# A change to a kernel

A Trainium2 kernel in raw Bass. Each change is traced through the code before it is run; then its result is given, and at the end why.

## The inputs

The reference program's inputs, by name, type and shape:

~~~text
dense_ctx: float32 [1024, 16]
ids: int32 [1024, 39]
tbl_0: float32 [125000, 16]
tbl_1: float32 [125000, 16]
tbl_2: float32 [12500, 16]
tbl_3: float32 [1000, 16]
tbl_4: float32 [1250, 16]
tbl_5: float32 [12500, 16]
tbl_6: float32 [12500, 16]
tbl_7: float32 [12500, 16]
tbl_8: float32 [1000, 16]
tbl_9: float32 [125000, 16]
tbl_10: float32 [125000, 16]
tbl_11: float32 [12500, 16]
tbl_12: float32 [1000, 16]
tbl_13: float32 [1250, 16]
tbl_14: float32 [1000, 16]
tbl_15: float32 [12500, 16]
tbl_16: float32 [1250, 16]
tbl_17: float32 [12500, 16]
tbl_18: float32 [125000, 16]
tbl_19: float32 [1000, 16]
tbl_20: float32 [1000, 16]
tbl_21: float32 [125000, 16]
tbl_22: float32 [1250, 16]
tbl_23: float32 [1000, 16]
tbl_24: float32 [1000, 16]
tbl_25: float32 [125000, 16]
tbl_26: float32 [1000, 16]
tbl_27: float32 [12500, 16]
tbl_28: float32 [1000, 16]
tbl_29: float32 [1000, 16]
tbl_30: float32 [125000, 16]
tbl_31: float32 [1000, 16]
tbl_32: float32 [1000, 16]
tbl_33: float32 [12500, 16]
tbl_34: float32 [12500, 16]
tbl_35: float32 [12500, 16]
tbl_36: float32 [1250, 16]
tbl_37: float32 [12500, 16]
tbl_38: float32 [1000, 16]
W_top1: float32 [272, 512]
b_top1: float32 [512]
W_top2: float32 [512, 256]
b_top2: float32 [256]
W_top3: float32 [256, 1]
L0_rec_W0: float32 [1521, 128]
L0_rec_W1: float32 [2496, 128]
L0_rec_W2: float32 [2496, 128]
L0_rec_b0: float32 [128]
L0_rec_b1: float32 [128]
L0_rec_b2: float32 [128]
~~~

## The kernel

This version passes the check below.

~~~python
from contextlib import ExitStack
import numpy as np
import concourse.bass as bass
from concourse import mybir
FP32 = mybir.dt.float32
FP32R = mybir.dt.float32r
BF16 = mybir.dt.bfloat16
ALU = mybir.AluOpType
ACT = mybir.ActivationFunctionType
B, F, D = 1024, 39, 16
L, H = 128, 64
BT = 128
NBT = B // BT
N = 512
DQ = N // BT
CPB = D // DQ
NCHUNK = NBT * CPB
SHIFTS = F // 2 + 1
SPT = 128 // F
R0 = SPT * F
T0 = -(-SHIFTS // SPT)
R0_LAST = (SHIFTS - (T0 - 1) * SPT) * F
T1 = -(-F // 2)
XPAIRS = T1 // 2
G0 = T0 // 2 + 1
GROUPS = 2 * XPAIRS + G0
SELS = G0
QUADS = XPAIRS // 2
SPLIT = (1, 3, 5, 7, 8)
WHOLE_RING = 7
SPLIT_RING = 4
GROUPS_WHOLE = GROUPS - 2 * len(SPLIT)
WAITING = 2
PIECES = 3
KS = PIECES * F
K_TOP = 272
M_TOP1 = 512
M_TOP2 = 256
DENSE = 16
COL_H0, COL_D0, COL_H1, COL_D1, COL_B2 = range(5)
COL_BT1 = 5
COL_BT2 = COL_BT1 + M_TOP1 // 128
COL_W3 = COL_BT2 + M_TOP2 // 128
COLS = COL_W3 + M_TOP2 // 128
ADDS = CPB - 1
EVACUATE0_AT = 3
TURN_AT = 6
L0_AT = (3, 4, 7, 9)
N_CONST = 10
def layer0_tiles(g):
    return [T0 - 1] if g == 0 else [2 * g - 2, 2 * g - 1]
def build(nc, dense_t, ids, tables, w0_fwd, w0_rev, w1, w2,
          wt1, wt2, columns, sel0, ident, x_dram, out):
    with ExitStack() as ctx:
        def sb(name, shape, dt=FP32):
            return ctx.enter_context(nc.sbuf_tensor(name, shape, dt))
        def psum(name, shape, dt=FP32):
            return ctx.enter_context(nc.psum_tensor(name, shape, dt))
        def sem(name):
            return ctx.enter_context(nc.semaphore(name))
        idx = sb("idx", [BT, F], mybir.dt.int32)
        emb = sb("emb", [BT, F * D])
        pieces = sb("pieces", [BT, PIECES, F * D], BF16)
        xs = sb("xs", [128, D * BT], BF16)
        w0_sb = sb("w0_sb", [R0, T0, L])
        w1_sb = sb("w1_sb", [128, T1, L])
        w2_sb = sb("w2_sb", [128, T1, L])
        whigh = sb("whigh", [128, 2, len(SPLIT), 2, L], FP32R)
        wlow = sb("wlow", [128, 2, len(SPLIT), 2, L], FP32R)
        sel0_sb = sb("sel0_sb", [KS, T0 + 1, R0], BF16)
        ident_sb = sb("ident_sb", [128, 128], BF16)
        cols_sb = sb("cols_sb", [128, COLS])
        wt1_sb = sb("wt1_sb", [128, 2, M_TOP1])
        wt1d_sb = sb("wt1d_sb", [DENSE, M_TOP1])
        wt2_sb = xs[:, :].bitcast(FP32).rearrange("p (c m) -> p c m", m=M_TOP2)
        dense_sb = sb("dense_sb", [DENSE, B])
        xdup = sb("xdup", [R0, N])
        xb = sb("xb", [128, T1, N])
        h1 = sb("h1", [128, N])
        h2 = sb("h2", [128, N])
        z = sb("z", [128, WHOLE_RING, 2, N])
        zfull = sb("zfull", [128, WAITING, 2, N])
        zhigh = sb("zhigh", [128, SPLIT_RING, 2, N], FP32R)
        zlow = sb("zlow", [128, SPLIT_RING, 2, N], FP32R)
        w0r_sb = zfull[0:R0, 0, :, :].rearrange("p a n -> p (a n)")[:, 0:T0 * L].rearrange("p (t l) -> p t l", l=L)
        dir01 = sb("dir01", [128, 2, N])
        dir2 = sb("dir2", [128, 2, N])
        sum01 = sb("sum01", [128, N])
        sum2 = sb("sum2", [128, N])
        half = sb("half", [128, 2, N // 2])
        feat = sb("feat", [128, 2, B])
        t1 = z[:, 0:2, :, :].rearrange("p a b n -> p (a b) n")
        t2 = z[:, 2, :, :]
        y_sb = xb[0:1, 0:2, :].rearrange("p a n -> p (a n)")
        acc0 = psum("acc0", [128, N])
        acc1 = psum("acc1", [128, N])
        acc2 = psum("acc2", [128, N])
        turned = psum("turned", [128, 2 * N], BF16)
        selp = psum("selp", [128, 2, 2, N])
        const_in = sem("const_in")
        w0_in = sem("w0_in")
        w0_zeroed = sem("w0_zeroed")
        w0_ready = sem("w0_ready")
        idx_in = sem("idx_in")
        gather_turns = sem("gather_turns")
        gathered = sem("gathered")
        split = sem("split")
        turned_ready = sem("turned_ready")
        xs_ready = sem("xs_ready")
        sel_ready = sem("sel_ready")
        xdup_ready = sem("xdup_ready")
        x_stored = sem("x_stored")
        spread_turns = sem("spread_turns")
        xb_in = [sem(f"xb_in{i}") for i in range(QUADS)]
        pad_zeroed = sem("pad_zeroed")
        z_ready = sem("z_ready")
        full_ready = sem("full_ready")
        high_ready = sem("high_ready")
        low_ready = sem("low_ready")
        w_split = sem("w_split")
        multiplied = sem("multiplied")
        h_ready = [sem(f"h{i + 1}_ready") for i in range(2)]
        dir_ready = [sem(f"dir{i}_ready") for i in range(3)]
        sum01_done = sem("sum01_done")
        sum2_done = sem("sum2_done")
        folded = sem("folded")
        late_in = sem("late_in")
        top_acc = sem("top_acc")
        top_act = sem("top_act")
        y_ready = sem("y_ready")
        y_out = sem("y_out")
        block = ctx.enter_context(nc.Block())
        def zi(s, phase, g, last=False):
            off = {"L1": 0, "L0": XPAIRS, "L2": XPAIRS if last else XPAIRS + G0}[phase]
            return G0 + GROUPS * s + off + g
        kinds = [False] * G0
        for s_ in range(NCHUNK):
            layer12_kinds = [g in SPLIT for g in range(XPAIRS)]
            kinds += layer12_kinds + ([] if s_ == NCHUNK - 1 else [False] * G0) + layer12_kinds
        rank = [sum(k == kinds[i] for k in kinds[:i]) for i in range(len(kinds))]
        place = {(kinds[i], rank[i]): i for i in range(len(kinds))}
        class Group:
            def __init__(self, s, q, phase, g, last=False, first=False):
                ref = s if isinstance(s, int) else CPB + q
                i = g if first else zi(ref, phase, g, last)
                self.split = kinds[i]
                ring = SPLIT_RING if self.split else WHOLE_RING
                self.slot = rank[i] % ring
                self.wait_slot = rank[i] % WAITING
                before = place.get((self.split, rank[i] - ring), -1)
                lap = 0 if isinstance(s, int) else s - ref
                per = kinds[G0:G0 + GROUPS].count(self.split)
                self.count = i + 1 + GROUPS * lap
                self.kind_count = rank[i] + 1 + per * lap
                self.free = before + 1 + GROUPS * lap
                self.wait_free = self.kind_count - WAITING
        assert CPB * GROUPS_WHOLE % WHOLE_RING == 0 and CPB * 2 * len(SPLIT) % SPLIT_RING == 0
        def wait_past(eng, sem, n):
            if not isinstance(n, int) or n > 0:
                eng.wait_ge(sem, n)
        def steps(eng, body):
            for q in range(CPB):
                body(0, q, False)
            with eng.Fori(1, NBT - 1) as bt:
                for q in range(CPB):
                    body(bt, q, False)
            for q in range(CPB):
                body(NBT - 1, q, q == CPB - 1)
        def dir_freed(bt, q):
            return ADDS * bt + (q - 1 if q < 2 else 1)
        def more(bt):
            return not isinstance(bt, int) or bt < NBT - 1
        @block.sync
        def _(sp):
            def load_idx(bt):
                sp.dma_start(idx[:, :], ids[bass.ds(bt * BT, BT), :]).then_inc(idx_in, 16)
            load_idx(0)
            body = (T0 - 1) * R0
            sp.dma_start(w0_sb[:, 0:T0 - 1, :], w0_fwd[0:body, :].rearrange("(t p) l -> p t l", p=R0)).then_inc(w0_in, 16)
            sp.dma_start(w0_sb[0:R0_LAST, T0 - 1, :], w0_fwd[body:body + R0_LAST, :]).then_inc(w0_in, 16)
            sp.wait_ge(w0_zeroed, 1)
            sp.dma_start(w0r_sb[F:R0, 0, :], w0_rev[F:R0, :]).then_inc(w0_in, 16)
            sp.dma_start(w0r_sb[:, 1:T0 - 1, :], w0_rev[R0:body, :].rearrange("(t p) l -> p t l", p=R0)).then_inc(w0_in, 16)
            sp.dma_start(w0r_sb[0:R0_LAST, T0 - 1, :], w0_rev[body:body + R0_LAST, :]).then_inc(w0_in, 16)
            def prefetch(bt):
                sp.wait_ge(gathered, 16 * F * (bt + 1))
                load_idx(bt + 1)
            def store_x(c, q):
                sp.wait_ge(xdup_ready, c + 1)
                sp.dma_start(x_dram[q % 2, :, :], xdup[0:F, :]).then_inc(x_stored, 16)
            def spread_x(c, q, k, used=None):
                if k == 0:
                    sp.wait_ge(x_stored, 16 * (c + 1))
                    sp.sem_inc(spread_turns)
                if used:
                    sp.wait_ge(full_ready if used.split else z_ready, used.kind_count)
                for odd in range(2):
                    tiles = 4 - (odd and k == QUADS - 1)
                    src = x_dram[q % 2, 8 * k + odd:8 * k + odd + 2 * tiles - 1:2, :]
                    sp.dma_start(xb[odd * H:(odd + 1) * H, 4 * k:4 * k + tiles, :],
                                 src.unsqueeze(0).broadcast_to([H, tiles, N])).then_inc(xb_in[k], 16)
            def step(bt, q, last):
                s = bt * CPB + q
                if q == 0 and more(bt):
                    prefetch(bt)
                if not last:
                    store_x(s + 1, q + 1)
                    for k in range(QUADS):
                        spread_x(s + 1, q + 1, k, used=Group(s, q, "L2", 2 * k + 1))
            store_x(0, 0)
            for k in range(QUADS):
                spread_x(0, 0, k)
            steps(sp, step)
            sp.wait_ge(sel_ready, SELS * NCHUNK)
            sp.dma_start(wt2_sb, wt2.rearrange("(c p) m -> p c m", p=128)).then_inc(late_in, 16)
            sp.wait_ge(y_ready, 2)
            sp.dma_start(out, y_sb[:, :]).then_inc(y_out, 16)
            sp.wait_ge(y_out, 16)
        @block.gpsimd
        def _(pool):
            def gather(bt, f0, f1):
                if f0 == 0:
                    pool.wait_ge(idx_in, 16 * (bt + 1))
                    wait_past(pool, split, 4 * bt)
                    if not isinstance(bt, int):
                        pool.sem_inc(gather_turns)
                for f in range(f0, f1):
                    pool.indirect_dma_start(
                        out=emb[:, f * D:(f + 1) * D], out_offset=None, in_=tables[f],
                        in_offset=bass.IndirectOffsetOnAxis(ap=idx[:, f:f + 1], axis=0),
                    ).then_inc(gathered, 16)
            def add_chunk(total, direct, bt, q, done):
                if q > 1:
                    pool.wait_ge(done, ADDS * bt + q - 1)
                pool.tensor_tensor(total[:, :], direct[:, 0, :] if q == 1 else total[:, :], direct[:, q % 2, :],
                                   ALU.add).then_inc(done, 1)
            def step(bt, q, last):
                s = bt * CPB + q
                if q < 2 and more(bt):
                    gather(bt + 1, *((0, F // 2) if q == 0 else (F // 2, F)))
                if q == 0:
                    return
                if q == 1:
                    wait_past(pool, folded, 4 * bt)
                pool.wait_ge(dir_ready[0], s + 1)
                pool.wait_ge(dir_ready[1], s + 1)
                add_chunk(sum01, dir01, bt, q, sum01_done)
                pool.wait_ge(dir_ready[2], s + 1)
                add_chunk(sum2, dir2, bt, q, sum2_done)
                if q == CPB - 1:
                    for i, (total, done) in enumerate(((sum01, sum01_done), (sum2, sum2_done))):
                        pool.wait_ge(done, ADDS * (bt + 1))
                        pool.tensor_tensor(half[:, i, :], total[:, 0:N // 2], total[:, N // 2:N], ALU.add).then_inc(folded, 1)
                    for i in range(2):
                        pool.wait_ge(folded, 1)
                        pool.wait_ge(folded, 4 * bt + 1 + i)
                        pool.tensor_tensor(feat[:, i, bass.ds(bt * BT, BT)], half[:, i, 0:BT], half[:, i, BT:2 * BT],
                                           ALU.add).then_inc(folded, 1)
            gather(0, 0, F)
            steps(pool, step)
        @block.scalar
        def _(act):
            def load(dst, src):
                act.dma_start(dst, src).then_inc(const_in, 16)
            load(ident_sb[:, :], ident)
            load(sel0_sb[:, :, :], sel0)
            load(dense_sb[:, :], dense_t)
            load(cols_sb[:, :], columns)
            body = (T1 - 1) * 128
            for dst, src in ((w1_sb, w1), (w2_sb, w2)):
                load(dst[:, 0:T1 - 1, :], src[0:body, :].rearrange("(t p) l -> p t l", p=128))
                load(dst[0:H, T1 - 1, :], src[body:body + H, :])
            load(wt1_sb[:, :, :], wt1[0:256, :].rearrange("(c p) m -> p c m", p=128))
            load(wt1d_sb[:, :], wt1[256:K_TOP, :])
            act.wait_ge(const_in, 16 * N_CONST)
            def turn_copy(bt, hf):
                act.wait_ge(turned_ready, 2 * bt + hf + 1)
                act.activation(xs[0:KS, hf * 2 * N:(hf + 1) * 2 * N], turned[0:KS, :], ACT.Copy).then_inc(xs_ready, 1)
            def dup_copy(c):
                act.wait_ge(sel_ready, SELS * c + 1)
                wait_past(act, x_stored, 16 * c)
                act.activation(xdup[:, :], selp[0:R0, 0, 0, :], ACT.Copy).then_inc(xdup_ready, 1)
            def high_part(grp):
                act.wait_ge(full_ready, grp.kind_count)
                wait_past(act, multiplied, grp.free)
                act.activation(zhigh[:, grp.slot, :, :], zfull[:, grp.wait_slot, :, :], ACT.Copy).then_inc(high_ready, 1)
            def relu(dst, src, col, rows=slice(0, 128)):
                return act.activation(dst, src, ACT.Relu, bias=cols_sb[rows, col:col + 1])
            def evacuate0(s, nxt, first=False):
                act.wait_ge(multiplied, G0 if first else zi(s, "L0", G0 - 1) + 1)
                for p in (0, H):
                    relu(h1[p:p + H, :], acc0[0:H, :], COL_H0, slice(0, H)).then_inc(h_ready[0], 1)
                wait_past(act, sum01_done, dir_freed(*nxt))
                relu(dir01[0:H, nxt[1] % 2, :], acc0[H:128, :], COL_D0, slice(H, 128)).then_inc(dir_ready[0], 1)
            def evacuate1(s, q):
                act.wait_ge(multiplied, zi(s, "L1", XPAIRS - 1) + 1)
                for p in (0, H):
                    relu(h2[p:p + H, :], acc1[0:H, :], COL_H1, slice(0, H)).then_inc(h_ready[1], 1)
                relu(dir01[H:128, q % 2, :], acc1[H:128, :], COL_D1, slice(H, 128)).then_inc(dir_ready[1], 1)
            def evacuate2(bt, s, q, last):
                act.wait_ge(multiplied, zi(s, "L2", XPAIRS - 1, last) + 1)
                wait_past(act, sum2_done, dir_freed(bt, q))
                relu(dir2[:, q % 2, :], acc2[:, :], COL_B2).then_inc(dir_ready[2], 1)
            turn_copy(0, 0)
            turn_copy(0, 1)
            dup_copy(0)
            evacuate0(-1, (0, 0), first=True)
            def step(bt, q, last):
                s = bt * CPB + q
                for g in range(XPAIRS):
                    if g in SPLIT:
                        high_part(Group(s, q, "L1", g, last))
                    if g == 5 and not last:
                        dup_copy(s + 1)
                evacuate1(s, q)
                for g in range(XPAIRS):
                    if g in SPLIT:
                        high_part(Group(s, q, "L2", g, last))
                    if g == EVACUATE0_AT and not last:
                        evacuate0(s, (bt, q + 1) if q < CPB - 1 else (bt + 1, 0))
                    if g == TURN_AT and q >= 2 and more(bt):
                        turn_copy(bt + 1, q - 2)
                evacuate2(bt, s, q, last)
            steps(act, step)
            na = 0
            for nh in range(B // N):
                for m in range(M_TOP1 // 128):
                    na += 1
                    act.wait_ge(top_acc, na)
                    act.activation(t1[:, m, :], [acc0, acc1, acc2][m % 3][:, :], ACT.Relu,
                                   bias=cols_sb[:, COL_BT1 + m:COL_BT1 + m + 1]).then_inc(top_act, 1)
                for m in range(M_TOP2 // 128):
                    na += 1
                    act.wait_ge(top_acc, na)
                    act.activation(t2[:, m, :], selp[:, 0, m, :], ACT.Relu,
                                   bias=cols_sb[:, COL_BT2 + m:COL_BT2 + m + 1]).then_inc(top_act, 1)
                na += 1
                act.wait_ge(top_acc, na)
                act.activation(y_sb[:, nh * N:(nh + 1) * N], selp[0:1, 1, 0, :], ACT.Copy).then_inc(y_ready, 1)
        @block.vector
        def _(dve):
            dve.memset(w0r_sb[:, 0, :], 0.0).then_inc(w0_zeroed, 1)
            dve.memset(xb[H:128, T1 - 1, :], 0.0).then_inc(pad_zeroed, 1)
            dve.wait_ge(w0_in, 16 * 5)
            dve.wait_ge(w0_zeroed, 1)
            dve.tensor_tensor(w0_sb[:, 0:T0 - 1, :], w0_sb[:, 0:T0 - 1, :], w0r_sb[:, 0:T0 - 1, :], ALU.add).then_inc(w0_ready, 1)
            dve.tensor_tensor(w0_sb[0:R0_LAST, T0 - 1, :], w0_sb[0:R0_LAST, T0 - 1, :], w0r_sb[0:R0_LAST, T0 - 1, :],
                              ALU.add).then_inc(w0_ready, 1)
            def split_step(bt, i, first=False):
                if i == 0:
                    dve.wait_ge(gathered, 16 * F * (bt + 1))
                    if not first:
                        dve.wait_ge(turned_ready, 2 * bt)
                else:
                    dve.wait_ge(split, 4 * bt + i)
                if i == 0:
                    ins = dve.tensor_copy(pieces[:, 0, :], emb[:, :])
                elif i == 1:
                    ins = dve.tensor_tensor(emb[:, :], emb[:, :], pieces[:, 0, :], ALU.subtract)
                elif i == 2:
                    ins = dve.tensor_copy(pieces[:, 1, :], emb[:, :])
                else:
                    ins = dve.tensor_tensor(pieces[:, 2, :], emb[:, :], pieces[:, 1, :], ALU.subtract)
                ins.then_inc(split, 1)
            def z0(c, g, grp):
                wait_past(dve, multiplied, grp.free)
                dve.wait_ge(sel_ready, SELS * c + g + 1)
                if g == 0:
                    dve.wait_ge(xdup_ready, c + 1)
                    dve.tensor_tensor(z[0:R0_LAST, grp.slot, 0, :], selp[0:R0_LAST, 0, 1, :], xdup[0:R0_LAST, :],
                                      ALU.mult).then_inc(z_ready, 1)
                else:
                    dve.tensor_tensor(z[0:R0, grp.slot, :, :], selp[0:R0, g % 2, :, :],
                                      xdup[:, :].unsqueeze(1).broadcast_to([R0, 2, N]), ALU.mult).then_inc(z_ready, 1)
            def z12(h, g, grp):
                if grp.split:
                    wait_past(dve, low_ready, grp.wait_free)
                    dst, ready = zfull[:, grp.wait_slot, :, :], full_ready
                else:
                    wait_past(dve, multiplied, grp.free)
                    dst, ready = z[:, grp.slot, :, :], z_ready
                dve.tensor_tensor(dst, xb[:, 2 * g:2 * g + 2, :], h[:, :].unsqueeze(1).broadcast_to([128, 2, N]),
                                  ALU.mult).then_inc(ready, 1)
            def low_part(grp):
                dve.wait_ge(high_ready, grp.kind_count)
                wait_past(dve, multiplied, grp.free)
                dve.tensor_tensor(zlow[:, grp.slot, :, :], zfull[:, grp.wait_slot, :, :],
                                  zhigh[:, grp.slot, :, :].bitcast(FP32), ALU.subtract).then_inc(low_ready, 1)
            def products(h, s, q, phase, last):
                waiting = None
                for g in range(XPAIRS):
                    if phase == "L1" and g % 2 == 0:
                        dve.wait_ge(xb_in[g // 2], 32 * (s + 1))
                    grp = Group(s, q, phase, g, last)
                    z12(h, g, grp)
                    if waiting:
                        low_part(waiting)
                    waiting = grp if grp.split else None
                assert waiting is None
            dve.wait_ge(const_in, 16 * N_CONST)
            dve.wait_ge(pad_zeroed, 1)
            for layer, w in enumerate((w1_sb, w2_sb)):
                for i, g in enumerate(SPLIT):
                    dve.tensor_copy(whigh[:, layer, i, :, :], w[:, 2 * g:2 * g + 2, :]).then_inc(w_split, 1)
                for i, g in enumerate(SPLIT):
                    dve.wait_ge(w_split, (2 * layer + 1) * len(SPLIT))
                    dve.tensor_tensor(wlow[:, layer, i, :, :], w[:, 2 * g:2 * g + 2, :],
                                      whigh[:, layer, i, :, :].bitcast(FP32), ALU.subtract).then_inc(w_split, 1)
            for i in range(4):
                split_step(0, i, first=True)
            for g in range(G0):
                z0(0, g, Group(0, 0, "L0", g, first=True))
            def step(bt, q, last):
                s = bt * CPB + q
                dve.wait_ge(h_ready[0], 2 * (s + 1))
                products(h1, s, q, "L1", last)
                if q == 2 and more(bt):
                    for i in range(4):
                        split_step(bt + 1, i)
                if not last:
                    for g in range(G0):
                        z0(s + 1, g, Group(s, q, "L0", g))
                dve.wait_ge(h_ready[1], 2 * (s + 1))
                products(h2, s, q, "L2", last)
            steps(dve, step)
        @block.tensor
        def _(pe):
            pe.wait_ge(const_in, 16 * N_CONST)
            def turn(bt, hf):
                pe.wait_ge(split, 4 * (bt + 1))
                wait_past(pe, xs_ready, 2 * bt + hf)
                pv = pieces[:, :, :].rearrange("p a (f d) -> p d (a f)", d=D)
                for k in range(D // 2):
                    last = pe.transpose(turned[0:KS, k * BT:(k + 1) * BT], pv[:, hf * (D // 2) + k, :], ident_sb[:, :])
                last.then_inc(turned_ready, 1)
            def select(c, q, p, first=False, used=None):
                if p == 2:
                    pe.wait_ge(xdup_ready, c + 1)
                if used:
                    pe.wait_ge(z_ready, used.kind_count)
                tiles = [T0] + layer0_tiles(0) if p == 0 else layer0_tiles(p)
                cols = xs[0:KS, q % CPB * N:(q % CPB + 1) * N]
                for i, t in enumerate(tiles):
                    ins = pe.matmul(selp[0:R0, p % 2, i, :], sel0_sb[:, t, :], cols, start=True, stop=True)
                ins.then_inc(sel_ready, 1)
            def used_by(s, q, p, first=False):
                return Group(s, q, "L0", p - 2, first=first) if p >= 2 else None
            def layer0(c, g, grp, first=False):
                if g == 0 and not first:
                    pe.wait_ge(h_ready[0], 2 * c)
                    pe.wait_ge(dir_ready[0], c)
                pe.wait_ge(z_ready, grp.kind_count)
                for i, t in enumerate(layer0_tiles(g)):
                    rows = R0_LAST if t == T0 - 1 else R0
                    ins = pe.matmul(acc0[:, :], w0_sb[0:rows, t, :], z[0:rows, grp.slot, i, :],
                                    start=(g == 0), stop=(g == G0 - 1 and i == 1))
                ins.then_inc(multiplied, 1)
            def layer12(acc, layer, w, g, grp):
                if grp.split:
                    k = SPLIT.index(g)
                    pe.wait_ge(high_ready, grp.kind_count)
                    for i in range(2):
                        for part in (whigh, wlow):
                            pe.matmul(acc[:, :], part[:, layer, k, i, :], zhigh[:, grp.slot, i, :], start=False, stop=False)
                    pe.wait_ge(low_ready, grp.kind_count)
                    for i in range(2):
                        ins = pe.matmul(acc[:, :], whigh[:, layer, k, i, :], zlow[:, grp.slot, i, :], start=False, stop=False)
                else:
                    pe.wait_ge(z_ready, grp.kind_count)
                    for i in range(2):
                        t = 2 * g + i
                        rows = H if t == T1 - 1 else 128
                        ins = pe.matmul(acc[:, :], w[0:rows, t, :], z[0:rows, grp.slot, i, :], start=(t == 0), stop=(t == T1 - 1))
                ins.then_inc(multiplied, 1)
            turn(0, 0)
            turn(0, 1)
            pe.wait_ge(xs_ready, 1)
            pe.wait_ge(w0_ready, 2)
            pe.wait_ge(w_split, 4 * len(SPLIT))
            for p in range(G0):
                select(0, 0, p, first=True, used=used_by(0, 0, p, first=True))
            for g in range(G0):
                layer0(0, g, Group(0, 0, "L0", g, first=True), first=True)
            def step(bt, q, last):
                s = bt * CPB + q
                nq = q + 1
                if not last and nq in (2, CPB):
                    pe.wait_ge(xs_ready, 2 * bt + (2 if nq == 2 else 3))
                wait_past(pe, h_ready[1], 2 * s)
                wait_past(pe, dir_ready[1], s)
                for g in range(XPAIRS):
                    layer12(acc1, 0, w1_sb, g, Group(s, q, "L1", g, last))
                    if not last and g in L0_AT:
                        select(s + 1, nq, L0_AT.index(g), used=used_by(s, q, L0_AT.index(g)))
                if not last:
                    for g in range(G0):
                        layer0(s + 1, g, Group(s, q, "L0", g))
                wait_past(pe, dir_ready[2], s)
                for g in range(XPAIRS):
                    layer12(acc2, 1, w2_sb, g, Group(s, q, "L2", g, last))
                    if not last:
                        if g == TURN_AT and q >= 2 and more(bt):
                            turn(bt + 1, q - 2)
            steps(pe, step)
            pe.wait_ge(folded, 4 * NBT)
            pe.wait_ge(late_in, 16)
            na = 0
            per = M_TOP1 // 128 + M_TOP2 // 128
            for nh in range(B // N):
                cols = slice(nh * N, (nh + 1) * N)
                for m in range(M_TOP1 // 128):
                    ms = slice(m * 128, (m + 1) * 128)
                    acc = [acc0, acc1, acc2][m % 3]
                    if nh == 0 and m == 0:
                        pe.wait_ge(dir_ready[2], NCHUNK)
                    if nh > 0 and m < 3:
                        pe.wait_ge(top_act, per * nh)
                    if m == 3:
                        pe.wait_ge(top_act, per * nh + 1)
                    pe.matmul(acc[:, :], wt1_sb[:, 0, ms], feat[:, 0, cols], start=True, stop=False)
                    pe.matmul(acc[:, :], wt1_sb[:, 1, ms], feat[:, 1, cols], start=False, stop=False)
                    pe.matmul(acc[:, :], wt1d_sb[:, ms], dense_sb[:, cols], start=False, stop=True).then_inc(top_acc, 1)
                pe.wait_ge(top_act, per * nh + M_TOP1 // 128)
                for m in range(M_TOP2 // 128):
                    for k in range(M_TOP1 // 128):
                        ins = pe.matmul(selp[:, 0, m, :], wt2_sb[:, k, m * 128:(m + 1) * 128], t1[:, k, :],
                                        start=(k == 0), stop=(k == M_TOP1 // 128 - 1))
                    ins.then_inc(top_acc, 1)
                pe.wait_ge(top_act, per * (nh + 1))
                if nh > 0:
                    pe.wait_ge(y_ready, nh)
                for k in range(M_TOP2 // 128):
                    ins = pe.matmul(selp[0:1, 1, 0, :], cols_sb[:, COL_W3 + k:COL_W3 + k + 1], t2[:, k, :], start=(k == 0), stop=(k == 1))
                ins.then_inc(top_acc, 1)
def shape_constants():
    sel0 = np.zeros((PIECES, F, T0 + 1, SPT, F), np.float32)
    for t in range(T0):
        for k in range(SPT):
            if t * SPT + k < SHIFTS:
                for f in range(F):
                    sel0[:, (f + t * SPT + k) % F, t, k, f] = 1
    for f in range(F):
        sel0[:, f, T0, :, f] = 1
    bf = np.dtype("bfloat16")
    return (sel0.reshape(KS, T0 + 1, R0).astype(bf), np.eye(128).astype(bf))
def column_vectors(inputs):
    b0, b1, b2, bt1, bt2, w3 = (np.asarray(inputs[n]).ravel() for n in
                                ("L0_rec_b0", "L0_rec_b1", "L0_rec_b2", "b_top1", "b_top2", "W_top3"))
    rows = [np.concatenate([b[i:i + H]] * 2) for b in (b0, b1) for i in (0, H)] + [b2]
    rows += list(bt1.reshape(-1, 128)) + list(bt2.reshape(-1, 128)) + list(w3.reshape(-1, 128))
    return np.ascontiguousarray(np.stack(rows).T)
def kernel(**inputs):
    import concourse.bacc as bacc
    from concourse.bass_utils import run_bass_kernel_spmd
    nc = bacc.Bacc("TRN2", target_bir_lowering=False, num_devices=1)
    sel0, ident = shape_constants()
    w0 = np.asarray(inputs["L0_rec_W0"])
    f = np.arange(F)[None, :]
    g = (f + np.arange(SHIFTS)[:, None]) % F
    arrays = {"dense_t": np.ascontiguousarray(np.asarray(inputs["dense_ctx"]).T), "ids": np.asarray(inputs["ids"])}
    for i in range(F):
        arrays[f"tbl_{i}"] = np.asarray(inputs[f"tbl_{i}"])
    arrays.update(
        w0_fwd=np.ascontiguousarray(w0[(f * F + g).ravel()]), w0_rev=np.ascontiguousarray(w0[(g * F + f).ravel()]),
        w1=np.asarray(inputs["L0_rec_W1"]), w2=np.asarray(inputs["L0_rec_W2"]), wt1=np.asarray(inputs["W_top1"]),
        wt2=np.asarray(inputs["W_top2"]), columns=column_vectors(inputs), sel0=sel0, ident=ident)
    aps = {name: nc.dram_tensor(f"in_{name}", a.shape, mybir.dt.from_np(a.dtype), kind="ExternalInput").ap()
           for name, a in arrays.items()}
    out = nc.dram_tensor("out_y", (1, B), FP32, kind="ExternalOutput").ap()
    x_dram = nc.dram_tensor("x_dram", (2, F, N), FP32, kind="Internal").ap()
    tables = [aps.pop(f"tbl_{i}") for i in range(F)]
    build(nc, tables=tables, x_dram=x_dram, out=out, **aps)
    r = run_bass_kernel_spmd(nc, [{f"in_{name}": a for name, a in arrays.items()}], core_ids=[0])
    return np.asarray(r.results[0]["out_y"]).reshape(B, 1)
~~~

## The check

Each version is built for the chip and then run in the instruction-level simulator with its race detector on. The run must end, and the outputs must be finite and agree with the reference within bounds. A version can fail by a data race, a semaphore race, a deadlock, NaN or inf, wrong values, a read of memory that it has not written, or a refusal by the build. The simulator fills memory that was never written with NaN and refuses most reads of bytes that still belong to an earlier tile. The race detector takes semaphore waits and drains, with what follows from them, as order. Queue order serves between TensorE's matmuls and transposes, except in the row-tile case below; on another engine it does not order a compute instruction's write after an earlier compute instruction's read, whatever the distance. It also counts as data races, when nothing orders them, two engines on one PSUM bank and 32-partition quadrant, reads included; two matmuls from different row tiles of one tiling mode into one bank and quadrant; and two Pool instructions in which different Q7 cores both read or both write the same 16 partitions, the cores being counted from each operand's start partition. A wait on an engine's compute instruction covers its earlier compute instructions. Most reads of SBUF or PSUM bytes last written under another tensor's name are refused, padding included.

## Change 1, to the kernel above

~~~diff
--- before.py
+++ after.py
@@ -43,9 +43,10 @@
 COL_W3 = COL_BT2 + M_TOP2 // 128
 COLS = COL_W3 + M_TOP2 // 128
 ADDS = CPB - 1
-EVACUATE0_AT = 3
+EVACUATE0_AT = 5
+EVACUATE2_AT = 3
 TURN_AT = 6
-L0_AT = (3, 4, 7, 9)
+L0_AT = (3, 4, 6, 9)
 N_CONST = 10
 def layer0_tiles(g):
     return [T0 - 1] if g == 0 else [2 * g - 2, 2 * g - 1]
@@ -94,9 +95,12 @@
         y_sb = xb[0:1, 0:2, :].rearrange("p a n -> p (a n)")
         acc0 = psum("acc0", [128, N])
         acc1 = psum("acc1", [128, N])
-        acc2 = psum("acc2", [128, N])
-        turned = psum("turned", [128, 2 * N], BF16)
         selp = psum("selp", [128, 2, 2, N])
+        spare = psum("spare", [128, 2, N])
+        acc2 = spare[:, 0, :]
+        turned = spare[:, 1, :].bitcast(BF16)
+        def pair(p):
+            return spare if p == 2 else selp[:, p % 3 % 2, :, :]
         const_in = sem("const_in")
         w0_in = sem("w0_in")
         w0_zeroed = sem("w0_zeroed")
@@ -298,9 +302,9 @@
                     relu(h2[p:p + H, :], acc1[0:H, :], COL_H1, slice(0, H)).then_inc(h_ready[1], 1)
                 relu(dir01[H:128, q % 2, :], acc1[H:128, :], COL_D1, slice(H, 128)).then_inc(dir_ready[1], 1)
             def evacuate2(bt, s, q, last):
-                act.wait_ge(multiplied, zi(s, "L2", XPAIRS - 1, last) + 1)
+                act.wait_ge(multiplied, Group(s, q, "L2", XPAIRS - 1, last).count)
                 wait_past(act, sum2_done, dir_freed(bt, q))
-                relu(dir2[:, q % 2, :], acc2[:, :], COL_B2).then_inc(dir_ready[2], 1)
+                relu(dir2[:, q % 2, :], acc2, COL_B2).then_inc(dir_ready[2], 1)
             turn_copy(0, 0)
             turn_copy(0, 1)
             dup_copy(0)
@@ -308,6 +312,8 @@
             def step(bt, q, last):
                 s = bt * CPB + q
                 for g in range(XPAIRS):
+                    if g == EVACUATE2_AT and not (isinstance(s, int) and s == 0):
+                        evacuate2(bt if q else bt - 1, s - 1, (q - 1) % CPB, False)
                     if g in SPLIT:
                         high_part(Group(s, q, "L1", g, last))
                     if g == 5 and not last:
@@ -320,14 +326,15 @@
                         evacuate0(s, (bt, q + 1) if q < CPB - 1 else (bt + 1, 0))
                     if g == TURN_AT and q >= 2 and more(bt):
                         turn_copy(bt + 1, q - 2)
-                evacuate2(bt, s, q, last)
+                if last:
+                    evacuate2(bt, s, q, last)
             steps(act, step)
             na = 0
             for nh in range(B // N):
                 for m in range(M_TOP1 // 128):
                     na += 1
                     act.wait_ge(top_acc, na)
-                    act.activation(t1[:, m, :], [acc0, acc1, acc2][m % 3][:, :], ACT.Relu,
+                    act.activation(t1[:, m, :], [acc0[:, :], acc1[:, :], acc2][m % 3], ACT.Relu,
                                    bias=cols_sb[:, COL_BT1 + m:COL_BT1 + m + 1]).then_inc(top_act, 1)
                 for m in range(M_TOP2 // 128):
                     na += 1
@@ -367,10 +374,10 @@
                 dve.wait_ge(sel_ready, SELS * c + g + 1)
                 if g == 0:
                     dve.wait_ge(xdup_ready, c + 1)
-                    dve.tensor_tensor(z[0:R0_LAST, grp.slot, 0, :], selp[0:R0_LAST, 0, 1, :], xdup[0:R0_LAST, :],
+                    dve.tensor_tensor(z[0:R0_LAST, grp.slot, 0, :], pair(0)[0:R0_LAST, 1, :], xdup[0:R0_LAST, :],
                                       ALU.mult).then_inc(z_ready, 1)
                 else:
-                    dve.tensor_tensor(z[0:R0, grp.slot, :, :], selp[0:R0, g % 2, :, :],
+                    dve.tensor_tensor(z[0:R0, grp.slot, :, :], pair(g)[0:R0, :, :],
                                       xdup[:, :].unsqueeze(1).broadcast_to([R0, 2, N]), ALU.mult).then_inc(z_ready, 1)
             def z12(h, g, grp):
                 if grp.split:
@@ -433,18 +440,17 @@
                 for k in range(D // 2):
                     last = pe.transpose(turned[0:KS, k * BT:(k + 1) * BT], pv[:, hf * (D // 2) + k, :], ident_sb[:, :])
                 last.then_inc(turned_ready, 1)
-            def select(c, q, p, first=False, used=None):
+            def select(c, q, p, used):
                 if p == 2:
+                    wait_past(pe, dir_ready[2], c - 1)
+                if p == 3:
                     pe.wait_ge(xdup_ready, c + 1)
-                if used:
                     pe.wait_ge(z_ready, used.kind_count)
                 tiles = [T0] + layer0_tiles(0) if p == 0 else layer0_tiles(p)
                 cols = xs[0:KS, q % CPB * N:(q % CPB + 1) * N]
                 for i, t in enumerate(tiles):
-                    ins = pe.matmul(selp[0:R0, p % 2, i, :], sel0_sb[:, t, :], cols, start=True, stop=True)
+                    ins = pe.matmul(pair(p)[0:R0, i, :], sel0_sb[:, t, :], cols, start=True, stop=True)
                 ins.then_inc(sel_ready, 1)
-            def used_by(s, q, p, first=False):
-                return Group(s, q, "L0", p - 2, first=first) if p >= 2 else None
             def layer0(c, g, grp, first=False):
                 if g == 0 and not first:
                     pe.wait_ge(h_ready[0], 2 * c)
@@ -461,37 +467,37 @@
                     pe.wait_ge(high_ready, grp.kind_count)
                     for i in range(2):
                         for part in (whigh, wlow):
-                            pe.matmul(acc[:, :], part[:, layer, k, i, :], zhigh[:, grp.slot, i, :], start=False, stop=False)
+                            pe.matmul(acc, part[:, layer, k, i, :], zhigh[:, grp.slot, i, :], start=False, stop=False)
                     pe.wait_ge(low_ready, grp.kind_count)
                     for i in range(2):
-                        ins = pe.matmul(acc[:, :], whigh[:, layer, k, i, :], zlow[:, grp.slot, i, :], start=False, stop=False)
+                        ins = pe.matmul(acc, whigh[:, layer, k, i, :], zlow[:, grp.slot, i, :], start=False, stop=False)
                 else:
                     pe.wait_ge(z_ready, grp.kind_count)
                     for i in range(2):
                         t = 2 * g + i
                         rows = H if t == T1 - 1 else 128
-                        ins = pe.matmul(acc[:, :], w[0:rows, t, :], z[0:rows, grp.slot, i, :], start=(t == 0), stop=(t == T1 - 1))
+                        ins = pe.matmul(acc, w[0:rows, t, :], z[0:rows, grp.slot, i, :], start=(t == 0), stop=(t == T1 - 1))
                 ins.then_inc(multiplied, 1)
             turn(0, 0)
             turn(0, 1)
-            pe.wait_ge(xs_ready, 1)
+            pe.wait_ge(xs_ready, 2)
             pe.wait_ge(w0_ready, 2)
             pe.wait_ge(w_split, 4 * len(SPLIT))
             for p in range(G0):
-                select(0, 0, p, first=True, used=used_by(0, 0, p, first=True))
+                select(0, 0, p, used=Group(0, 0, "L0", 0, first=True))
             for g in range(G0):
                 layer0(0, g, Group(0, 0, "L0", g, first=True), first=True)
             def step(bt, q, last):
                 s = bt * CPB + q
                 nq = q + 1
-                if not last and nq in (2, CPB):
-                    pe.wait_ge(xs_ready, 2 * bt + (2 if nq == 2 else 3))
+                if not last:
+                    pe.wait_ge(xs_ready, 2 * bt + (2 if q < CPB - 1 else 3))
                 wait_past(pe, h_ready[1], 2 * s)
                 wait_past(pe, dir_ready[1], s)
                 for g in range(XPAIRS):
-                    layer12(acc1, 0, w1_sb, g, Group(s, q, "L1", g, last))
+                    layer12(acc1[:, :], 0, w1_sb, g, Group(s, q, "L1", g, last))
                     if not last and g in L0_AT:
-                        select(s + 1, nq, L0_AT.index(g), used=used_by(s, q, L0_AT.index(g)))
+                        select(s + 1, nq, L0_AT.index(g), used=Group(s, q, "L0", 0))
                 if not last:
                     for g in range(G0):
                         layer0(s + 1, g, Group(s, q, "L0", g))
@@ -510,16 +516,16 @@
                 cols = slice(nh * N, (nh + 1) * N)
                 for m in range(M_TOP1 // 128):
                     ms = slice(m * 128, (m + 1) * 128)
-                    acc = [acc0, acc1, acc2][m % 3]
+                    acc = [acc0[:, :], acc1[:, :], acc2][m % 3]
                     if nh == 0 and m == 0:
                         pe.wait_ge(dir_ready[2], NCHUNK)
                     if nh > 0 and m < 3:
                         pe.wait_ge(top_act, per * nh)
                     if m == 3:
                         pe.wait_ge(top_act, per * nh + 1)
-                    pe.matmul(acc[:, :], wt1_sb[:, 0, ms], feat[:, 0, cols], start=True, stop=False)
-                    pe.matmul(acc[:, :], wt1_sb[:, 1, ms], feat[:, 1, cols], start=False, stop=False)
-                    pe.matmul(acc[:, :], wt1d_sb[:, ms], dense_sb[:, cols], start=False, stop=True).then_inc(top_acc, 1)
+                    pe.matmul(acc, wt1_sb[:, 0, ms], feat[:, 0, cols], start=True, stop=False)
+                    pe.matmul(acc, wt1_sb[:, 1, ms], feat[:, 1, cols], start=False, stop=False)
+                    pe.matmul(acc, wt1d_sb[:, ms], dense_sb[:, cols], start=False, stop=True).then_inc(top_acc, 1)
                 pe.wait_ge(top_act, per * nh + M_TOP1 // 128)
                 for m in range(M_TOP2 // 128):
                     for k in range(M_TOP1 // 128):
~~~

### Trace

1. The hunks, in order.
 - Constants: `EVACUATE0_AT` goes 3→5, `EVACUATE2_AT = 3` is new, `L0_AT` becomes (3, 4, 6, 9).
 - PSUM: `acc2` and `turned` become views of a new `spare` [128, 2, N]; `pair(p)` maps selection p to `spare` or half of `selp`.
 - ACT: `evacuate2` waits on `Group(...).count`. It is called one step late inside L1, plus once at the very end.
 - DVE `z0` reads `pair(g)`.
 - PE `select`: new waits on `dir_ready[2]`, `xdup_ready` and `z_ready`; `used_by` goes.
 - PE `xs_ready` waits: 2 in the prologue, and one in every non-last step.
 - `layer12` and the top layers take ready-made access patterns.

2. Constants by hand: SHIFTS 20, SPT 3, R0 117, T0 7, T1 20, XPAIRS 10, G0 4, GROUPS 24, CPB 4, NCHUNK 32. `pair`: p=0 → selp half 0, p=1 → half 1, p=2 → spare, p=3 → 3%3%2 = 0 → half 0.

3. Is there PSUM space? acc0 1 bank, acc1 1, selp 4, spare 2 = 8 banks, the full count. `spare[:, 1, :].bitcast(BF16)` is [128, 1024] bf16 = 2 KiB, one bank. The transposes fill k*128 for 8 k, even unit-step runs, so each lands at its own address, and their output dtype still matches `pieces`. `acc2` is the other bank, so a transpose at L2 g=6, which clears its bank's bits, leaves the open acc2 sum alone. All accesses carry the name `spare`. Legal.

4. Can selection p=2 overwrite `acc2` before ACT has read it? In step s, `select(s + 1, nq, 2)` does `wait_past(pe, dir_ready[2], c - 1)` with c = s+1, so dir_ready[2] ≥ s, meaning chunks 0..s-1 are evacuated. The acc2 contents are chunk s-1's L2, evacuated by ACT in step s before `high_part(3)`. For s=0 the value is 0 and is skipped, with nothing in acc2. In the prologue c-1 = -1, also skipped. Closed.

5. Can p=2 overwrite `turned` before ACT has copied it? `turn(bt+1, 0)` is in step q=2 and `turn(bt+1, 1)` in step q=3. Step q=3 waits xs_ready ≥ 2bt+3, which covers the first copy. Step (bt+1, 0) waits 2(bt+1)+2 = 2bt+4, covering the second. With bt=0: q=0..2 wait 2, q=3 waits 3; bt=1, q=0 waits 4. In the last block q=0..2 wait 16, the total of 8 blocks × 2 copies, and q=3 is last and skips. The prologue waits 2 before any select. Every value is reachable. Closed by `2 * bt + (2 if q < CPB - 1 else 3)`.

6. Opposite direction: can L2 or `turn` write spare while DVE's z0(g=2) still reads it? Before L2, PE runs `layer0(s + 1, 2, ...)`, which waits `z_ready` for that very group. L2's first acc2 matmul and the turn at g=6 follow on the PE queue. ACT's later reads of both banks wait on those PE increments. No two engines meet on a spare bank.

7. selp reuse. p=3 rewrites both banks of half 0. Their readers are ACT `dup_copy` (bank 0) and DVE z0(0) (bank 1). p=3 waits `xdup_ready` ≥ c+1 and `z_ready` ≥ the kind_count of L0 group 0. In the prologue `Group(0, 0, "L0", 0, first=True)` has rank 0, count 1, correct. p=0 of the next chunk rewrites half 0 after z0(3), and p=1 rewrites half 1 after z0(1). The preceding step's layer0 groups 0..3 waited z_ready for all of them. `dup_copy` still reads `selp[0:R0, 0, 0, :]`, which is pair(0) tile 0, where tiles = [T0, 6] puts the duplicate selection.

8. Late `evacuate2` indices. Step (0,0) is skipped. Step (0,1): evacuate2(0, 0, 0). Loop q=0: evacuate2(bt-1, s-1, 3), where Group uses ref = 4+3 = 7 and lap = 4bt-1-7. At bt=1 lap = -4: count = zi(7, L2, 9)+1-96 = 4+168+14+9+1-96 = 100, and zi(3, L2, 9)+1 = 4+72+14+10 = 100. Equal. At bt=6 lap = 16 gives chunk 23, right. The negative term is only intermediate; the final wait is positive. Step (7,3): first chunk 30 with last False, then chunk 31 with last True, count 4+744+10+9+1 = 768, the final PE group (4 + 32*24 - 4 = 768). Each of the 32 chunks is evacuated once.

9. Does delayed evacuate2 overwrite a `dir2` half still being read by Pool? For chunk (bt,q') the wait is dir_freed(bt,q'). q'=0: 3bt-1, the add that consumed q=2 of the previous block. q'=1: 3bt, consuming the earlier q=3. q'=2 and 3: 3bt+1, the add of halves 0 and 1. Same halves, same counts. Ordered.

10. Is there a cycle through Pool now that dir_ready[2] comes later? Pool needs dir_ready[2] ≥ s+1 to finish chunk s, which ACT supplies in step s+1 at g=3. Among ACT's waits before that:
 - evacuate0 in step (bt,1), nxt q=2: sum01_done ≥ 3bt+1. Pool's add for q=1 is issued after dir_ready[0] and [1] of chunk 1, before its dir_ready[2] wait. evacuate1 of chunk 1 precedes on ACT.
 - nxt q=3: again 3bt+1, already met.
 - nxt q=0 of bt+1, in step (bt,3): 3bt+2, the add of q=2. Pool first needs dir_ready[2] of chunk 1, given in step (bt,2).
 - nxt q=1, in step (bt,0): 3bt, the sum01 add of the previous q=3. Pool first needs dir_ready[2] of chunk 2, given in step (bt-1,3).
 - evacuate2 of q'=2 in step (bt,3) needs Pool's sum2 add of q=1, fed by dir_ready[2] of chunk 1 in step (bt,2).
 The gathers between wait only on splits of an earlier block. No cycle.

11. PE against ACT. At L1 g=6 PE blocks on dir_ready[2] ≥ s. ACT at g=3 needs `multiplied` through L2 of step s-1, already issued by PE, and `high_part(1)`, whose product and ring slot come from earlier work. Neither needs PE past g=6. At g=9 p=3 waits on z0(0), which DVE issues after the L1 products; the whole groups' ring needs only older `multiplied` counts, and the split groups also wait on `low_ready`, which follows ACT's `high_part`. Closed.

12. EVACUATE0_AT 5: evacuate0 runs after `high_part(5)`, still within step s. PE reuses acc0 only in step s+1, after `h_ready[0]` and `dir_ready[0]`. evacuate1 of the next chunk still follows evacuate0's sum01_done wait on the same ACT stream. Safe.

13. xs overwrite: turn_copy(bt+1, 1) replaces columns for q=2, 3, last read by select in step (bt,2); it waits turned_ready from step (bt,3). Half 0 was last read in step (bt,0). Ordered. The top layers use acc2 as an access pattern after `dir_ready[2]` ≥ 32, now raised by the final evacuate2.

14. Weighing: the riskiest new access is selection p=2 into `spare`, over both the evacuated sum and the turned data. It is closed by `wait_past(pe, dir_ready[2], c - 1)`, the per-step `xs_ready` wait and layer0's `z_ready` wait. No fault was found; the small residue is how the builder lowers the negative intermediate of step 8. The forecast is a pass.

Verdict before the run: it passes the check (chance of passing: 92 in 100).

### Result

The version passed the check.

## Why change 1 passed

A near version failed with a data race:

~~~text
PsumBankConflict: PSUM bank conflict (core 0): Activation READ(spare) and the earlier PE WRITE(spare) both use PSUM bank 7, partitions 0-31, and nothing orders them: the earlier instruction is PE instruction #22 and engine Activation is only synchronized with PE instructions through #16.
Prior Instruction I-3252 :  PE Matmult out=[dt.float32@spare_set+512:[[1024, 117], [1, 512]]] in=[dt.bfloat16@xs_set:[[2048, 117], [1, 512]], dt.bfloat16@sel0_sb_set+351:[[936, 117], [1, 117]]] start_tensor_calc=True stop_tensor_calc=True tile_size=(128, 128) tile_position=(0, 0)  update:S[sel_ready]++1
[cut]
~~~

From that version to this one:

~~~diff
--- before.py
+++ after.py
@@ -481,5 +481,5 @@
             turn(0, 0)
             turn(0, 1)
-            pe.wait_ge(xs_ready, 1)
+            pe.wait_ge(xs_ready, 2)
             pe.wait_ge(w0_ready, 2)
             pe.wait_ge(w_split, 4 * len(SPLIT))
~~~

The weakest spot is the prologue. `spare[:, 1, :]` is both `turned` and the second tile of `pair(2)`, so `select(0, 0, 2, ...)` writes the bank that ACT reads in `turn_copy(0, 1)`. The guard is `pe.wait_ge(xs_ready, 2)`: both copies have finished before any selection.

The near version waited for 1, which covers only `turn_copy(0, 0)`. `w0_ready` and `w_split` come from DVE and say nothing of ACT.

The message fits. Sixteen transposes are followed by two matmuls each for p = 0, 1 and 2, so PE instruction #22 is p=2, tile 3: its operand `sel0_sb_set+351` is 3 × 117, and its output is `spare_set+512`. ACT synchronized through #16 is the wait for `turned_ready` 2, so the cut reader is likely `turn_copy(0, 1)`.

The rule, in the check and in the Trainium skill's PSUM page, is that two engines may not use one bank and quadrant unordered. In the kernel before the change a wait of 1 sufficed: selections wrote only `selp`, `turned` was another tensor, and chunk 0 reads only the first half of `xs`.

Later steps are kept by `2 * bt + (2 if q < CPB - 1 else 3)` for `turned` and `dir_ready[2]` for `acc2`.

On a chip. No chip run of this version is shown, and a pass in the simulator leaves that open.

The trace in hindsight. The forecast was right. Step 5 decided it, with "The prologue waits 2 before any select"; step 14 names the right access but lists only the per-step `xs_ready` wait.

Step 10, "The gathers between wait only on splits of an earlier block", is false: `gather` also has `pool.wait_ge(idx_in, 16 * (bt + 1))`. That load follows the previous block's gathers, so no cycle arises.

Step 12, "PE reuses acc0 only in step s+1", fails for s = 30: step 31 skips `layer0`, and the next use is the top layer, behind `dir_ready[2]` ≥ 32.

Step 1 calls all three waits in `select` new, but only the one on `dir_ready[2]` is. The kernel before the change already waited there on `xdup_ready` at p=2 and on `z_ready` at p=2 and 3; the change leaves both at p=3 only, with L0 group 0 as the `z_ready` count.

The pass settles the doubt that step 14 voices about the negative intermediate of step 8, for this build and the simulator.

To carry over. When a PSUM bank gains a second use, recheck every wait before the new writer, the prologue's included: where a count covered only the data the writer reads, the last reader of the bank it overwrites must now be covered too, by that count or by another wait or order.
